# A change to a kernel

A Trainium2 kernel in raw Bass. Each change is traced through the code before it is run; then its result is given, and at the end why.

## The inputs

From the reference program:

~~~python
kernel_name = 'mk_perceiver_d1_seqx_r4_b6d09a'
~~~

The reference program's inputs, by name, type and shape:

~~~text
x: float32 [1, 128, 512]
ctx_2048: float32 [1, 12544, 512]
L0_xattn_Wq: float32 [512, 2048]
L0_xattn_Wk: float32 [512, 2048]
L0_xattn_Wv: float32 [512, 2048]
L0_xattn_Wo: float32 [2048, 512]
L0_attn_log_decay: float32 [16]
L0_attn_Wq: float32 [512, 512]
L0_attn_Wk: float32 [512, 512]
L0_attn_Wv: float32 [512, 512]
L0_attn_Wo: float32 [512, 512]
L0_attn_Wg1: float32 [512, 32]
L0_attn_Wg2: float32 [32, 512]
L0_attn_norm_w: float32 [512]
L0_ffn_w1: float32 [2048, 512]
L0_ffn_b1: float32 [2048]
L0_ffn_ln_g: float32 [2048]
L0_ffn_ln_b: float32 [2048]
L0_ffn_w2: float32 [512, 2048]
L0_ffn_b2: float32 [512]
~~~

## The kernel

This version passes the check below. Parts that the changes do not touch are left out, as marked.

~~~python
from contextlib import ExitStack
import concourse.bass as bass
from concourse import mybir
P = 128
D = 512
KC = D // P
H = 16
HD = 128
SKV = 12544
CT = 2
CW = CT * P
NCH = SKV // CW
CHW = KC * CW + CT * D
PW = CHW // H
QW = 4 * PW
F = 2048
AH = 16
AHD = D // AH
WP = 16
EPS = 1e-5
# ... lines 21 to 23 left out
BLK = 2 * P
# ... lines 25 to 30 left out
MAGIC = 1.5 * 2.0 ** 23
# ... lines 32 to 37 left out
AX = mybir.AxisListType
# ... lines 39 to 47 left out
STEPS = make_steps()
NS = len(STEPS)
def user(c, last):
    of = [k for k, (_, a, w) in enumerate(STEPS) if a <= c < a + w]
    return of[-1] if last else of[0]
# ... lines 53 to 59 left out
def window(k):
    _, a, w = STEPS[k]
# ... lines 62 to 67 left out
def block_in(k, slot):
    _, a, w = STEPS[k]
    return next(c for c in range(a, a + w) if ring_slot(c) == slot)
def perceiver_layer(nc, x_d, ctx_d, qk_d, vo_d, aw_d, wg1_d, wg2_d, w12_d, ld_d, normw_d, b1_d,
                    lng_d, lnb_d, b2_d, ident_d, diff_d, mask_d, out_d):
    es = ExitStack()
    with es:
# ... lines 75 to 78 left out
        def sem(name):
            return es.enter_context(nc.semaphore(name))
# ... lines 81 to 94 left out
        wter = sb("wter", 2 * D, BF16)
        ident = sb("ident", P)
        identb = sb("identb", P, BF16)
        ld = sb("ld", AH)
# ... lines 99 to 103 left out
        rl = sb("rl", 2)
        wabs = sb("wabs", 2 * WP)
        wsc = sb("wsc", 8)
        st = sb("st", 64)
        mhalf = sb("mhalf", AH)
# ... lines 109 to 113 left out
        tern = bulk[:, 0:WP * D].bitcast(BF16)
        b1b, lngb = (bulk[:, WP * D + n * F:WP * D + (n + 1) * F] for n in range(2))
        ring_vo = bulk[:, VO:VO + NVO * SL]
        aw_q, lnbb = (pt[:, n * 2 * F:(n + 1) * 2 * F].bitcast(F32) for n in range(2))
        b2b, nwb = wst[:, 0:D], wst[:, D:2 * D]
        aw_k, aw_v, aw_o = (nring[:, n * KC * D:(n + 1) * KC * D] for n in range(3))
        xin, x1 = (nring[:, 3 * KC * D + n * D:3 * KC * D + (n + 1) * D] for n in range(2))
# ... lines 121 to 125 left out
        ms = late[:, 8 * P:8 * P + 4 * AH]
        x2 = prob[:, 5 * D:6 * D]
# ... lines 128 to 142 left out
        def slot(k, n=1):
            return acc[:, k * D:(k + n) * D]
        def h_rows_t(n):
            return prob[:, n * D // 2:(n + 1) * D // 2].bitcast(BF16)
# ... lines 147 to 149 left out
            if n == 1:
                return bulk16[:, at:at + P]
            return bulk16[:, at:at + n * stride * SLOT].rearrange("p (n s) -> p n s", s=stride * SLOT)[:, :, 0:P]
        def t_part(c, lo):
            at = ring_slot(c) * SLOT + lo * 7 * BLK
            return bulk16[:, at:at + 7 * BLK]
        def whole_slot(ring, c):
            return ring[:, ring_slot(c) * SLOT:(ring_slot(c) + 1) * SLOT]
        def q_part(e, lo, blk=0, n=1):
            at = 2 * TRW + ((e * 2 + lo) * 7 + blk) * BLK
            return bulk16[:, at:at + n * BLK]
        def n_part(c, lo, blk):
            at = ring_slot(c) * SLOT + (lo * 7 + blk) * BLK
            return nring16[:, at:at + BLK]
        ps_s = pb("ps_s", 1024)
        ps_t = pb("ps_t", 1024)
        ps_v = pb("ps_v", 1024)
        ps_w = pb("ps_w", 1024)
        ps_u, ps_a = ps_v[:, 0:D], ps_v[:, D:2 * D]
        ps_b, ps_c = ps_w[:, 0:D], ps_w[:, D:2 * D]
        val_a, val_e = ps_v[:, D - BLK:D], ps_v[:, D:D + BLK]
# ... lines 171 to 176 stand in the diff
            return ps_s[:, D:D + cols(k)]
        def bank_e(k):
            return ps_s[:, D - cols(k):D]
        def bank_b(k):
            return ps_t[:, D - cols(k):D]
        def bank_d(k):
            return ps_t[:, D:D + cols(k)]
        def row_of(g):
            return (ps_w, ps_v)[g][:, D - BLK:D + BLK]
        def heads_of(k):
            return 2 * STEPS[k][0], 2 * STEPS[k][0] + 1
        def visit(k):
            return sum(e == STEPS[k][0] for e, _, _ in STEPS[:k])
        def alphas(k):
            return sum(visit(i) > 0 for i in range(k + 1))
        def vo_slot(f):
            return ring_vo[:, (f % NVO) * SL:(f % NVO + 1) * SL]
        def last_step(e):
            return max(k for k, step in enumerate(STEPS) if step[0] == e)
        Q_ORDER = [h for k in range(NP) for h in heads_of(k)]
        ABS_AT, QUANT_AT = 10, 50
        in_x = sem("in_x")
        in_const = sem("in_const")
        in_qk = [sem(f"in_qk{k}") for k in range(4)]
        in_vo = [sem(f"in_vo{k}") for k in range(NVO)]
        in_ctx = sem("in_ctx")
        in_nt = [sem(f"in_nt{g}") for g in range(2)]
        in_pt = [sem(f"in_pt{g}") for g in range(2)]
        in_w = [sem(f"in_w{k}") for k in range(2)]
        out_w = [sem(f"out_w{k}") for k in range(2)]
        in_tern = sem("in_tern")
        in_aw = sem("in_aw")
        in_aw2 = [sem(f"in_aw2{n}") for n in range(3)]
        in_bc = sem("in_bc")
        half_set = sem("half_set")
# ... lines 212 to 217 stand in the diff
        q_mm = sem("q_mm")
        q_cp = sem("q_cp")
        qk_mm = sem("qk_mm")
        q_even = sem("q_even")
        q_odd = sem("q_odd")
        q_sum = sem("q_sum")
        q_hi = sem("q_hi")
        q_lo = sem("q_lo")
        seeded = sem("seeded")
        t_sum = sem("t_sum")
        ctx_hi = sem("ctx_hi")
        ctx_lo = sem("ctx_lo")
        s1_done = sem("s1_done")
        s5_done = sem("s5_done")
        s6_done = sem("s6_done")
        s7_done = sem("s7_done")
        s3_done = sem("s3_done")
        s2_done = sem("s2_done")
        s4_done = sem("s4_done")
        a_copied = sem("a_copied")
        e_copied = sem("e_copied")
# ... lines 239 to 270 left out
        dec_m = sem("dec_m")
        rl_done = sem("rl_done")
        un_done = sem("un_done")
        ut_mm = sem("ut_mm")
        ut_cp = sem("ut_cp")
        o_mm = sem("o_mm")
        o_cp = sem("o_cp")
        out_mm = sem("out_mm")
        x2_done = sem("x2_done")
        p_mm = sem("p_mm")
        a_exp = sem("a_exp")
        a_silu = sem("a_silu")
        g1_cp = sem("g1_cp")
        sc_mm = sem("sc_mm")
        sc_dec = sem("sc_dec")
        ao_mm = sem("ao_mm")
        an_done = sem("an_done")
        at_mm = sem("at_mm")
        at_cp = sem("at_cp")
        ap_mm = sem("ap_mm")
        f_q = sem("f_q")
# ... lines 292 to 298 stand in the diff
        h_norm = sem("h_norm")
# ... lines 300 to 306 stand in the diff
        block = es.enter_context(nc.Block())
        def prep_at(k):
            return next((c for c in range(NCH) if SPLIT_AT[c] == k), None)
        def turned(engine, c):
            engine.wait_ge(in_nt[c % 2], 16 * (c // 2 + 1))
        def p_at(k, g, lo=0, blk=0):
            return (8 * WIN * P if g else 0) + (lo * (4, 3)[g] + blk) * cols(k)
        def pt_at(k):
            return (k % 2) * 2 * 7 * WIN * P
        def pp_part(k, lo, blk, n=1):
            at = p_at(k, blk // GROUP, lo, blk % GROUP)
            return pp[:, at:at + n * cols(k)]
        def prob_part(k, blk, n=1):
            return prob[:, (blk + 1) * cols(k):(blk + 1 + n) * cols(k)]
        def prob_of(k, g):
            return prob_part(k, (V21, V12)[g], 2)
        def scores_of(k, g):
            n = cols(k)
            return (ps_s, ps_t)[g][:, D - n:D + n]
        def nmax_of(k, g, before=0):
            at = (visit(k) - before) % 2 * H + heads_of(k)[g]
# ... lines 328 to 334 left out
        def _(sp):
# ... lines 336 to 359 left out
            sp.dma_start(ident[:, :], ident_d).then_inc(in_x, 16)
# ... lines 361 to 372 left out
            def store_w(n):
                sp.wait_ge(w_quant, n + 1)
                sp.dma_start(tern_d[n], wter[:, (n % 2) * D:(n % 2 + 1) * D]).then_inc(out_w[n % 2], 16)
# ... lines 376 to 412 left out
            sp.dma_start(ld[:, :], ld_d.rearrange("(o n) -> o n", o=1).to_broadcast([P, AH])).then_inc(in_const, 16)
            sp.dma_start(wg1[:, :], wg1_d).then_inc(in_const, 16)
            sp.dma_start(wg2[0:AHD, :], wg2_d).then_inc(in_const, 16)
# ... lines 416 to 426 left out
            for n in range(2):
                sp.wait_ge(out_w[n], 16 * WP)
                sp.dma_start(tern[:, n * WP * D:(n + 1) * WP * D].rearrange("p (n d) -> p n d", d=D),
                             tern_d[n * WP:(n + 1) * WP].rearrange("n p d -> p n d")).then_inc(in_tern, 16)
            for dst, src, n in ((nwb, normw_d, D), (b1b, b1_d, F), (lngb, lng_d, F), (lnbb, lnb_d, F), (b2b, b2_d, D)):
                sp.dma_start(dst, src.rearrange("(o n) -> o n", o=1).to_broadcast([P, n])).then_inc(in_bc, 16)
# ... lines 433 to 436 left out
        def _(pool):
            nc.gpsimd.memset(mhalf[:, :], -0.5).then_inc(half_set, 1)
            pool.wait_ge(half_set, 1)
            def rsqrt_guess(n, out, var, w):
                pool.wait_ge(lnx, n)
                nc.gpsimd.tensor_tensor(out, var, mhalf[:, 0:w], ALU.pow).then_inc(lna, 1)
            rsqrt_guess(1, st[:, 9:10], st[:, 8:9], 1)
# ... lines 444 to 446 left out
            def sum_t(j, at=None):
# ... lines 448 to 450 left out
                for dst, a, b in ((T1, B12, B11), (T2, B22, T1), (T3, B22, B12), (T4, B21, T2)):
                    nc.gpsimd.tensor_tensor(piece(stage, dst), piece(stage, a), piece(stage, b),
                                            ALU.subtract).then_inc(t_sum, 1)
                    sums_t[0] += 1
                    pool.wait_ge(t_sum, sums_t[0])
            totals = [0]
            def sums(k):
                if not visit(k):
                    return
                pool.wait_ge(al_done, alphas(k))
                h = heads_of(k)[0]
                total = lsum[:, h:h + 2]
                for b, op in ((alpha, ALU.mult), (rsum, ALU.add)):
                    nc.gpsimd.tensor_tensor(total, total, b[:, h:h + 2], op).then_inc(l_done, 1)
                    totals[0] += 1
                    pool.wait_ge(l_done, totals[0])
            sum_t(0)
            for k in range(NS):
                found = prep_at(k + 1)
                if k:
                    sums(k - 1)
                if found is not None:
                    sum_t(found, k)
                if k == ABS_AT + 2 * WP + 1:
                    pool.wait_ge(w_sum, 1)
# ... lines 476 to 485 stand in the diff
            nc.scalar.activation(xt[:, :], ps_s[:, 0:D], ACT.Copy).then_inc(ytc, 1)
            def q_copy(ii):
                act.wait_ge(q_mm, ii + 1)
                if ii:
                    act.wait_ge(qk_mm, 2 * ii)
                nc.scalar.activation(qt[:, :], ps_c[:, BLK:2 * BLK], ACT.Copy).then_inc(q_cp, 1)
            def q_out(ii):
                act.wait_ge(qk_mm, 2 * ii + 1)
                if ii >= 2:
                    act.wait_ge(q_lo, ii)
                nc.scalar.activation(q_piece(2 * ii), ps_u[:, :], ACT.Copy, scale=Q_SCALE).then_inc(q_even, 1)
            def q_hi_part(ii):
                act.wait_ge(q_sum, 4 * (ii + 1))
                nc.scalar.activation(q_part(STEPS[ii][0], 0, 0, 7), q_blocks(ii), ACT.Copy).then_inc(q_hi, 1)
            def split_hi(k):
                c = prep_at(k)
                if c is None:
                    return
                act.wait_ge(t_sum, 4 * (c + 1))
                if c >= RING:
                    turned(act, c - RING)
                nc.scalar.activation(t_part(c, 0), stage[:, 0:7 * BLK], ACT.Copy, scale=CTX_SCALE).then_inc(ctx_hi, 1)
            def exp_head(k, g):
# ... lines 509 to 516 left out
                nc.scalar.activation(prob_of(k, g), scores_of(k, g), ACT.Exp, bias=nmax_of(k, g), scale=EXP_SCALE,
                                     accum_out=total).then_inc(exp_done[g], 1)
            def hi_part(k, blk, n, sums):
# ... lines 520 to 525 left out
                nc.scalar.activation(pp_part(k, 0, blk, n), prob_part(k, blk, n), ACT.Copy, scale=P_SCALE).then_inc(hi_done, 1)
            def value_a(k):
# ... lines 528 to 530 left out
                nc.scalar.activation(val_b, val_a, ACT.Copy).then_inc(va_copied, 1)
            def value_e_u(k):
                act.wait_ge(v5_done, k + 1)
                act.wait_ge(d_done, min(k + 1 + LAG, NS))
                nc.scalar.activation(part_e[:, 0:BLK], val_e, ACT.Copy).then_inc(ve_copied, 1)
# ... lines 536 to 538 left out
                nc.scalar.activation(part_v[:, :], val_b, ACT.Copy).then_inc(vu_copied, 1)
            def step(k):
                ii = k + 2
                act.wait_ge(s1_done, k + 1)
                nc.scalar.activation(bank_b(k), bank_a(k), ACT.Copy).then_inc(a_copied, 1)
# ... lines 544 to 546 left out
                nc.scalar.activation(part_e[:, 0:cols(k)], bank_e(k), ACT.Copy).then_inc(e_copied, 1)
                act.wait_ge(s6_done, k + 1)
                nc.scalar.activation(part_u[:, 0:cols(k)], bank_b(k), ACT.Copy).then_inc(u_copied, 1)
# ... lines 550 to 573 left out
                if visit(k):
                    for g, h in enumerate(heads_of(k)):
                        last = nc.scalar.activation(alpha[:, h:h + 1], nmax_of(k, g, 1), ACT.Exp, bias=nmax_of(k, g), scale=-1.0)
                    last.then_inc(al_done, 1)
# ... lines 578 to 586 left out
                step(k)
            for f in range(H):
                act.wait_ge(ut_mm, f + 1)
                if f >= 2:
                    act.wait_ge(o_mm, f - 1)
                nc.scalar.activation(ut[:, (f % 2) * D:(f % 2 + 1) * D], ps_s[:, (f % 2) * D:(f % 2 + 1) * D],
                                     ACT.Copy).then_inc(ut_cp, 1)
                if f in (2, 3):
                    value_a(NS - 4 + f)
                    value_e_u(NS - 4 + f)
                if f == 8:
                    act.wait_ge(dec_p, 4)
                    nc.scalar.activation(decay[:, :], decay[:, :], ACT.Exp).then_inc(dec_e, 1)
            act.wait_ge(ytp, 2)
            nc.scalar.activation(slot(1), ps_t[:, 0:D], ACT.Copy).then_inc(ytc, 1)
            act.wait_ge(p_mm, 1)
            nc.scalar.activation(g1t[0:AHD, :], ps_a[0:AHD, 0:P], ACT.Copy).then_inc(g1_cp, 1)
            for n, src in enumerate((ps_s[:, 0:D], ps_s[:, D:2 * D])):
                act.wait_ge(p_mm, n + 2)
                nc.scalar.activation(slot(3 + 2 * n), src, ACT.Silu).then_inc(a_silu, 1)
            act.wait_ge(p_mm, 4)
# ... lines 608 to 637 stand in the diff
            def link(ins):
                chain[0] += 1
                ins.then_inc(dve, 1)
# ... lines 641 to 651 stand in the diff
                link(nc.vector.tensor_tensor(r, r, tmp, ALU.mult))
            def layer_norm(src, dst):
                link(nc.vector.bn_stats(st[:, 0:6], src))
                link(nc.vector.bn_aggr(st[:, 6:8], st[:, 0:6]))
                nc.vector.tensor_scalar(st[:, 8:9], st[:, 7:8], EPS, None, ALU.add).then_inc(lnx, 1)
                refine(st[:, 9:10], st[:, 8:9], st[:, 10:11])
                nc.vector.tensor_scalar(dst, src, st[:, 6:7], st[:, 9:10], ALU.subtract, ALU.mult).then_inc(ydone, 1)
            v.wait_ge(in_x, 32)
            link(nc.vector.tensor_copy(identb[:, :], ident[:, :]))
            layer_norm(xin0, y0)
            def q_out(ii):
                v.wait_ge(qk_mm, 2 * ii + 2)
                if ii >= 2:
                    v.wait_ge(q_lo, ii)
                nc.vector.tensor_scalar(q_piece(2 * ii + 1), ps_a[:, :], Q_SCALE, None, ALU.mult).then_inc(q_odd, 1)
            def q_four_sums(ii):
                v.wait_ge(q_even, ii + 1)
                v.wait_ge(q_odd, ii + 1)
                a21, a22, a11, a12, s1, s2, s3, s4 = (q32(ii)[:, n * BLK:(n + 1) * BLK]
                                                      for n in (0, 1 + A22, 1 + A11, 1 + A12, 1 + S1, 1 + S2, 1 + S3, 1 + S4))
                nc.vector.tensor_tensor(s1, a21, a22, ALU.add).then_inc(q_sum, 1)
                nc.vector.tensor_tensor(s3, a11, a21, ALU.subtract).then_inc(q_sum, 1)
                v.wait_ge(q_sum, 4 * ii + 1)
                nc.vector.tensor_tensor(s2, s1, a11, ALU.subtract).then_inc(q_sum, 1)
                v.wait_ge(q_sum, 4 * ii + 3)
                nc.vector.tensor_tensor(s4, a12, s2, ALU.subtract).then_inc(q_sum, 1)
            def q_lo_part(ii):
                v.wait_ge(q_hi, ii + 1)
                nc.vector.tensor_tensor(q_part(STEPS[ii][0], 1, 0, 7), q_blocks(ii), q_part(STEPS[ii][0], 0, 0, 7),
                                        ALU.subtract).then_inc(q_lo, 1)
            PIECES = ((0, 3), (3, 2), (5, 2))
            def split_lo(k, n):
# ... lines 684 to 688 left out
                nc.vector.scalar_tensor_tensor(t_part(c, 1)[:, at:at + m], stage[:, at:at + m], CTX_SCALE,
                                               t_part(c, 0)[:, at:at + m], ALU.mult, ALU.subtract).then_inc(ctx_lo, 1)
            maxima = [0]
            def add_and_max(k, g):
                dst, a, b, done = ((bank_e(k), bank_e(k), part_u, e_done), (bank_d(k), bank_b(k), part_e, d_done))[g]
                if g == 0:
                    v.wait_ge(mx_done, maxima[0])
                nc.vector.tensor_tensor_reduce(dst, a, b[:, 0:cols(k)], 1.0, (mx[:, 0:1], LOWEST)[g], ALU.add, ALU.max,
                                               accum_out=mx[:, 2 + g:3 + g]).then_inc(done, 1)
            def max_head(k, g):
                nc.vector.reduce_max(mx[:, g:g + 1], (bank_a, bank_b)[g](k), AX.X).then_inc(mx_done, 1)
                maxima[0] += 1
            def nm_head(k, g):
                v.wait_ge((e_done, d_done)[g], k + 1)
                if g:
                    v.wait_ge(mx_done, maxima[0])
                    link(nc.vector.tensor_tensor(mx[:, 3:4], mx[:, 1:2], mx[:, 3:4], ALU.max))
                whole = mx[:, 2 + g:3 + g]
                if visit(k):
                    nc.vector.scalar_tensor_tensor(nmax_of(k, g), whole, -EXP_SCALE, nmax_of(k, g, 1), ALU.mult,
                                                   ALU.min).then_inc(nm_done[g], 1)
                else:
                    nc.vector.tensor_scalar(nmax_of(k, g), whole, -EXP_SCALE, None, ALU.mult).then_inc(nm_done[g], 1)
            def prob_sum(k, n):
                dst, a, b, op = ((S1, V21, V22, ALU.add), (S3, V21, V11, ALU.subtract),
                                 (S2, S1, V11, ALU.subtract), (S4, S2, V12, ALU.subtract))[n]
# ... lines 715 to 724 left out
                nc.vector.tensor_tensor(prob_part(k, dst), prob_part(k, a), prob_part(k, b), op).then_inc(p_sum, 1)
            def lo_part(k, blk, n, place):
                v.wait_ge(hi_done, 5 * k + place)
                nc.vector.scalar_tensor_tensor(pp_part(k, 1, blk, n), prob_part(k, blk, n), P_SCALE, pp_part(k, 0, blk, n),
                                               ALU.mult, ALU.subtract).then_inc(lo_done, 1)
            def add_values(k, g):
# ... lines 731 to 734 left out
                if visit(k):
                    nc.vector.scalar_tensor_tensor(acc_of(h), acc_of(h), alpha[:, h:h + 1], row_of(g), ALU.mult,
                                                   ALU.add).then_inc(acc_done[g], 1)
                else:
                    nc.vector.tensor_copy(acc_of(h), row_of(g)).then_inc(acc_done[g], 1)
            def value_sum_d(k):
# ... lines 741 to 744 left out
                nc.vector.tensor_tensor(val_d, val_b, part_e[:, 0:BLK], ALU.subtract).then_inc(vd_done, 1)
            def value_sum_e(k):
                v.wait_ge(v3_done, k + 1)
                v.wait_ge(vu_copied, k + 1)
                nc.vector.tensor_tensor(val_e, part_v[:, :], val_e, ALU.subtract).then_inc(ve_done, 1)
            def quant(k, m):
# ... lines 751 to 754 left out
                if m == 0:
                    v.wait_ge(in_w[n % 2], 16 * (WP + n // 2 + 1))
                    nc.vector.tensor_scalar(piece, piece, wsc[:, 4 + n // WP:5 + n // WP], MAGIC, ALU.mult, ALU.add).then_inc(w_step, 1)
                elif m == 1:
                    v.wait_ge(w_step, 2 * n + 1)
                    nc.vector.tensor_scalar(piece, piece, -MAGIC, 1.0, ALU.add, ALU.min).then_inc(w_step, 1)
                else:
# ... lines 762 to 764 left out
                    nc.vector.tensor_scalar(wter[:, (n % 2) * D:(n % 2 + 1) * D], piece, -1.0, None, ALU.max).then_inc(w_quant, 1)
            def step(k):
# ... lines 767 to 787 left out
                if k == ABS_AT + 2 * WP + 1:
                    v.wait_ge(w_abs, 2 * WP)
                    nc.vector.tensor_reduce(wsc[:, 0:2], wabs[:, :].rearrange("p (m n) -> p m n", m=2), AX.X,
                                            ALU.add).then_inc(w_sum, 1)
                if k == QUANT_AT - 1:
                    v.wait_ge(w_all, 1)
                    link(nc.vector.tensor_scalar(wsc[:, 6:8], wsc[:, 2:4], 1.0 / (F * D), 1e-5, ALU.mult, ALU.max))
                    link(nc.vector.reciprocal(wsc[:, 4:6], wsc[:, 6:8]))
# ... lines 796 to 825 left out
            def norm_head(f):
# ... lines 827 to 831 left out
                nc.vector.reciprocal(rl[:, f % 2:f % 2 + 1], lsum[:, h:h + 1]).then_inc(rl_done, 1)
# ... lines 833 to 835 left out
                nc.vector.tensor_scalar(un[:, (f % 2) * D:(f % 2 + 1) * D], acc_of(h), rl[:, f % 2:f % 2 + 1],
                                        1.0 / (P_SCALE * CTX_SCALE), ALU.mult, ALU.mult).then_inc(un_done, 1)
            def o_copy(f):
# ... lines 839 to 841 left out
                nc.vector.tensor_copy(ot[:, (f % 3) * P:(f % 3 + 1) * P], ps_t[:, (f % 2) * D:(f % 2) * D + P]).then_inc(o_cp, 1)
# ... lines 843 to 850 left out
            for f in range(H):
# ... lines 852 to 856 left out
                    value_sum_d(k)
                    value_sum_e(k)
                    add_values(k, 1)
                    add_values(k, 0)
                if 4 <= f < 8:
                    v.wait_ge(in_const, 16 * 5)
                    nc.vector.tensor_tensor(dec3[:, f - 4], diff3, ld3[:, f - 4].to_broadcast([P, 4, P]), ALU.mult).then_inc(dec_p, 1)
                elif 10 <= f < 14:
                    v.wait_ge(dec_e, 1)
                    nc.vector.tensor_tensor(dec3[:, f - 10], dec3[:, f - 10], mask3, ALU.mult).then_inc(dec_m, 1)
            v.wait_ge(out_mm, H)
            v.wait_ge(in_xr, 16)
            link(nc.vector.tensor_tensor(x1[:, :], ps_u[:, :], xin[:, :], ALU.add))
            layer_norm(x1[:, :], slot(0))
            v.wait_ge(dec_m, 4)
            for j in range(4):
                v.wait_ge(sc_mm, j + 1)
                src = (ps_s[:, 0:D], ps_s[:, D:2 * D], ps_t[:, 0:D], ps_t[:, D:2 * D])[j]
                nc.vector.tensor_tensor(slot(8 + j), src, decay[:, j * D:(j + 1) * D], ALU.mult).then_inc(sc_dec, 1)
            v.wait_ge(a_exp, 1)
            v.wait_ge(ao_mm, 1)
# ... lines 878 to 884 stand in the diff
            nc.vector.tensor_tensor(slot(14).rearrange("p (h e) -> p h e", h=AH),
# ... lines 886 to 938 stand in the diff
            h_stats(2)
            h_stats(3)
            link(nc.vector.bn_aggr(st[:, 6:8], st[:, 24:48]))
            nc.vector.tensor_scalar(st[:, 8:9], st[:, 7:8], EPS, None, ALU.add).then_inc(lnx, 1)
            for n in range(4):
                last = nc.vector.scalar_tensor_tensor(slot(n), slot(4 + n), st[:, 6:7], lngb[:, n * D:(n + 1) * D],
                                                      ALU.subtract, ALU.mult)
            link(last)
            refine(st[:, 9:10], st[:, 8:9], st[:, 10:11])
            for n in range(4):
                nc.vector.scalar_tensor_tensor(slot(n), slot(n), st[:, 9:10], lnbb[:, n * D:(n + 1) * D], ALU.mult,
                                               ALU.add).then_inc(h_norm, 1)
            v.wait_ge(h_norm, 2)
            nc.vector.tensor_reduce(st[:, 48:49], slot(0, 2), AX.X, ALU.max, apply_absolute_value=True)
            v.wait_ge(h_sq, 4)
            link(nc.vector.tensor_reduce(st[:, 16:17], st[:, 20:24], AX.X, ALU.add))
            nc.vector.tensor_scalar(st[:, 12:13], st[:, 16:17], 1.0 / F, EPS, ALU.mult, ALU.add).then_inc(lnx, 1)
# ... lines 956 to 966 stand in the diff
        @block.tensor
        def _(pe):
            mm = nc.tensor.matmul
            def transposes(dst, src, n, idn):
                for k in range(n):
                    last = nc.tensor.transpose(dst[:, k * P:(k + 1) * P], src[:, k * P:(k + 1) * P], idn[:, :])
                return last
            pe.wait_ge(dve, 1)
            for bank in (ps_t[:, 0:D], ps_b):
                for c in range(KC):
                    mm(bank[:, c * P:(c + 1) * P], identb[:, :], identb[:, :], start=(c == 0), stop=(c == KC - 1), skip_group_check=True)
            pe.wait_ge(ydone, 1)
            transposes(ps_s, y0, KC, ident).then_inc(ytp, 1)
            pe.wait_ge(ytc, 1)
            def q_heads(ii):
                if ii >= 5:
                    pe.wait_ge(acc_done[0], ii - 4)
                for i in (2 * ii, 2 * ii + 1):
                    w = qk_slot(i)
                    pe.wait_ge(in_qk[qk_place(i)[0]], 16 * qk_place(i)[1])
                    for c in range(KC):
                        last = mm(ps_c[:, BLK + (i % 2) * HD:BLK + (i % 2 + 1) * HD], w[:, c * HD:(c + 1) * HD], xt[:, c * P:(c + 1) * P],
                                  start=(c == 0), stop=(c == KC - 1), skip_group_check=True)
                last.then_inc(q_mm, 1)
            def q_prime(i):
# ... lines 992 to 997 left out
                for c in range(KC):
                    last = mm((ps_u, ps_a)[i % 2][:, c * P:(c + 1) * P], w[:, D + c * P:D + (c + 1) * P],
                              qt[:, (i % 2) * HD:(i % 2 + 1) * HD], start=True, stop=True)
                last.then_inc(qk_mm, 1)
            def product(k, dst, a, b, first, last):
                e = STEPS[k][0]
                for c in range(2):
                    for qlo, tlo in ((0, 0), (0, 1), (1, 0)):
                        at = 0
                        for run in window(k)[1]:
                            n = run[2]
                            out = dst[:, at:at + n * P]
                            ins = mm(out if n == 1 else out.rearrange("p (n m) -> p n m", m=P),
                                     q_part(e, qlo, a)[:, c * P:(c + 1) * P], t_moving(k, run, tlo, b, c),
                                     start=(first and c == 0 and qlo == 0 and tlo == 0 and at == 0),
                                     stop=(last and c == 1 and qlo == 1 and at + n * P == cols(k)), skip_group_check=True)
                            at += n * P
                return ins
            def value_product(k, dst, a, b, first, last):
                w = STEPS[k][2]
                g = a // GROUP
                for n, slot in enumerate(window(k)[0]):
                    c = block_in(k, slot)
                    for plo, clo in ((0, 0), (0, 1), (1, 0)):
                        tile = pt_at(k) + p_at(k, g, plo, a % GROUP) + n * P
                        ins = mm(dst, pt[:, tile:tile + P], n_part(c, clo, b), start=(first and n == 0 and plo == 0 and clo == 0),
                                 stop=(last and n == w - 1 and plo == 1), skip_group_check=True)
                return ins
            def values(k):
                _, lowest, w = STEPS[k]
# ... lines 1028 to 1054 left out
            def step(k):
                _, a, w = STEPS[k]
# ... lines 1057 to 1089 left out
            def turn(f):
# ... lines 1091 to 1094 left out
                transposes(ps_s[:, (f % 2) * D:(f % 2 + 1) * D], un[:, (f % 2) * D:(f % 2 + 1) * D], KC, ident).then_inc(ut_mm, 1)
            def finish(f):
# ... lines 1097 to 1102 left out
                for c in range(KC):
                    half = (c + 2) % KC
                    last = mm(ps_t[:, (f % 2) * D:(f % 2) * D + HD], w[:, half * HD:(half + 1) * HD],
                              ut[:, (f % 2) * D + c * P:(f % 2) * D + (c + 1) * P], start=(c == 0), stop=(c == KC - 1))
                last.then_inc(o_mm, 1)
            def add_out(f):
                w = vo_slot(f)
                pe.wait_ge(o_cp, f + 1)
                mm(ps_u[:, :], ot[:, (f % 3) * P:(f % 3 + 1) * P], w[:, D:2 * D], start=(f == 0), stop=(f == H - 1),
                   skip_group_check=True).then_inc(out_mm, 1)
            turn(0)
            turn(1)
            finish(0)
            for f in range(1, H):
                if f + 1 < H:
                    turn(f + 1)
                finish(f)
                if f in (1, 2):
                    values(NS - 3 + f)
                if f == 3:
                    pe.wait_ge(acc_done[1], NS)
                    pe.wait_ge(acc_done[0], NS)
                    add_out(0)
                if f == 4:
                    add_out(1)
                if f >= 4:
# ... lines 1129 to 1138 stand in the diff
            yt = slot(1)
            for c in range(KC):
                last = mm(ps_a[0:AHD, 0:P], wg1[:, c * AHD:(c + 1) * AHD], yt[:, c * P:(c + 1) * P], start=(c == 0),
                          stop=(c == KC - 1))
            last.then_inc(p_mm, 1)
            for n, (w, s) in enumerate(((aw_q, in_aw), (aw_k, in_aw2[0]))):
                pe.wait_ge(s, 16)
                for e in range(KC):
                    for c in range(KC):
                        last = mm(ps_s[:, n * D + e * P:n * D + (e + 1) * P], w[:, c * D + e * P:c * D + (e + 1) * P],
                                  yt[:, c * P:(c + 1) * P], start=(c == 0), stop=(c == KC - 1))
                last.then_inc(p_mm, 1)
            pe.wait_ge(g1_cp, 1)
            mm(ps_b[:, :], g1t[0:AHD, :], wg2[0:AHD, :], start=True, stop=True).then_inc(p_mm, 1)
            pe.wait_ge(in_aw2[1], 16)
            for c in range(KC):
                last = mm(ps_a[:, :], yt[:, c * P:(c + 1) * P], aw_v[:, c * D:(c + 1) * D], start=(c == 0),
# ... lines 1156 to 1168 stand in the diff
                for e in range(4):
                    h = 4 * e + j
                    last = mm(ps_u[:, h * AHD:(h + 1) * AHD], slot(8 + j)[:, e * P:(e + 1) * P],
# ... lines 1172 to 1180 stand in the diff
                last = mm(ps_c[:, :], slot(1)[:, c * P:(c + 1) * P], aw_o[:, c * D:(c + 1) * D], start=False,
# ... lines 1182 to 1211 stand in the diff
            last.then_inc(f2_mm, 1)
def kernel(x, ctx_2048, L0_xattn_Wq, L0_xattn_Wk, L0_xattn_Wv, L0_xattn_Wo, L0_attn_log_decay, L0_attn_Wq,
           L0_attn_Wk, L0_attn_Wv, L0_attn_Wo, L0_attn_Wg1, L0_attn_Wg2, L0_attn_norm_w, L0_ffn_w1, L0_ffn_b1,
           L0_ffn_ln_g, L0_ffn_ln_b, L0_ffn_w2, L0_ffn_b2):
    import numpy as np
    import concourse.bacc as bacc
    from concourse.bass_utils import run_bass_kernel_spmd
    def rows(w):
        n, m = w.shape[0] // P, w.shape[1]
        return w.reshape(n, P, m).transpose(1, 0, 2).reshape(P, n * m)
    ctx = np.asarray(ctx_2048).reshape(NCH, CT, P, D)
    ctx_t = ctx.reshape(NCH, CW, KC, P).transpose(0, 3, 2, 1).reshape(NCH, P, KC * CW)
    ctx_n = ctx.transpose(0, 2, 1, 3).reshape(NCH, P, CT * D)
    packed = np.concatenate([ctx_t, ctx_n], axis=2).reshape(NCH, P, 4, QW).transpose(0, 2, 1, 3)
    def heads(w):
        return np.asarray(w).reshape(KC, P, H, HD).transpose(2, 1, 0, 3).reshape(H, P, KC * HD)
    wk_t = np.asarray(L0_xattn_Wk).T.reshape(H, HD, D)
    wo = np.asarray(L0_xattn_Wo).reshape(H, HD, D)
    s, t = np.arange(P)[:, None], np.arange(P)[None, :]
    w1 = rows(np.asarray(L0_ffn_w1).T).reshape(P, WP, D).transpose(1, 0, 2)
    w2 = np.asarray(L0_ffn_w2).T.reshape(WP, P, D)
    arrays = {
# ... lines 1234 to 1247 left out
        "ident": np.eye(P, dtype=np.float32),
# ... lines 1249 to 1261 left out
~~~

## The check

Each version is built for the chip and then run in the instruction-level simulator with its race detector on. The run must end, and the outputs must be finite and agree with the reference within bounds. A version can fail by a data race, a semaphore race, a deadlock, NaN or inf, wrong values, a read of memory that it has not written, or a refusal by the build. The simulator fills memory that was never written with NaN and refuses most reads of bytes that still belong to an earlier tile.

## Change 1, to the kernel above

~~~diff
--- before.py
+++ after.py
@@ -171,6 +171,10 @@
         val_b, val_d = ps_w[:, D - BLK:D], ps_w[:, D:D + BLK]
         def h_turned(n):
             return (ps_t, ps_s)[n // 2][:, (n % 2) * D:(n % 2) * D + D // 2].bitcast(BF16)
+        def h_bank(n):
+            return (ps_s, ps_t)[n // 2][:, (n % 2) * D:(n % 2 + 1) * D]
+        def h_bits(n):
+            return slot(12 + n // 2)[:, (n % 2) * D // 2:(n % 2 + 1) * D // 2].bitcast(BF16)
         def cols(k):
             return STEPS[k][2] * P
         def bank_a(k):
@@ -212,6 +216,11 @@
         dve = sem("dve")
         lnx = sem("lnx")
         lna = sem("lna")
+        ms_inv = sem("ms_inv")
+        ms_root = sem("ms_root")
+        h_seed = sem("h_seed")
+        f2_b = sem("f2_b")
+        x2_read = sem("x2_read")
         ydone = sem("ydone")
         ytp = sem("ytp")
         ytc = sem("ytc")
@@ -292,7 +301,6 @@
         f_tp = sem("f_tp")
         f_tc = sem("f_tc")
         h_mm = sem("h_mm")
-        h_done = sem("h_done")
         h_exp = sem("h_exp")
         h_silu = sem("h_silu")
         h_gelu = sem("h_gelu")
@@ -300,7 +308,7 @@
         h_sq = sem("h_sq")
         f2_q = sem("f2_q")
         f2_tp = sem("f2_tp")
-        f2_tc = sem("f2_tc")
+        f2_tc = [sem(f"f2_tc{g}") for g in range(2)]
         f2_mm = sem("f2_mm")
         res = sem("res")
         stored = sem("stored")
@@ -476,10 +484,9 @@
                     nc.gpsimd.partition_all_reduce(wsc[:, 2:4], wsc[:, 0:2], P, bass.bass_isa.ReduceOp.add).then_inc(w_all, 1)
             sums(NS - 1)
             rsqrt_guess(2, st[:, 9:10], st[:, 8:9], 1)
-            rsqrt_guess(3, ms[:, 2 * AH:3 * AH], ms[:, AH:2 * AH], AH)
-            for n in range(4, 8):
-                k = 9 if n % 2 == 0 else 13
-                rsqrt_guess(n, st[:, k:k + 1], st[:, k - 1:k], 1)
+            rsqrt_guess(3, st[:, 9:10], st[:, 8:9], 1)
+            rsqrt_guess(4, st[:, 9:10], st[:, 8:9], 1)
+            rsqrt_guess(5, st[:, 13:14], st[:, 12:13], 1)
         @block.scalar
         def _(act):
             act.wait_ge(ytp, 1)
@@ -608,30 +615,39 @@
             nc.scalar.activation(slot(12), ps_b[:, :], ACT.Tanh, scale=0.5).then_inc(a_exp, 1)
             act.wait_ge(p_mm, 5)
             nc.scalar.activation(slot(7), ps_a[:, :], ACT.Silu).then_inc(a_silu, 1)
-            nc.scalar.activation(rl[0:1, 0:1], mhalf[0:1, 0:1], ACT.Gelu)
+            nc.scalar.activation(rl[0:1, 0:1], ident[0:1, 0:1], ACT.Sqrt)
+            act.wait_ge(ms_inv, 1)
+            nc.scalar.activation(ms[:, 2 * AH:3 * AH], ms[:, 3 * AH:4 * AH], ACT.Sqrt).then_inc(ms_root, 1)
+            nc.scalar.activation(rl[0:1, 1:2], mhalf[0:1, 0:1], ACT.Gelu)
             act.wait_ge(at_mm, 1)
             nc.scalar.activation(slot(1), ps_t[:, 0:D], ACT.Copy).then_inc(at_cp, 1)
-            act.wait_ge(ap_mm, 1)
+            act.wait_ge(x2_read, 1)
             nc.scalar.activation(x2[:, :], ps_c[:, :], ACT.Copy).then_inc(x2_done, 1)
             act.wait_ge(f_tp, 1)
             nc.scalar.activation(prob[:, :].bitcast(BF16)[:, 0:D], ps_a[:, 0:D // 2].bitcast(BF16), ACT.Copy).then_inc(f_tc, 1)
             def h_tanh(n):
-                act.wait_ge(h_done, n + 1)
-                nc.scalar.activation(slot(8 + n), slot(n), ACT.Tanh, scale=0.5).then_inc(h_exp, 1)
+                act.wait_ge(h_mm, n + 1)
+                act.wait_ge(h_seed, 4)
+                nc.scalar.activation(slot(8 + n), h_bank(n), ACT.Tanh, scale=st[:, 50:51]).then_inc(h_exp, 1)
             h_tanh(0)
             h_tanh(1)
             for n in range(4):
                 act.wait_ge(h_silu, n + 1)
-                nc.scalar.activation(slot(4 + n), slot(8 + n), ACT.Gelu, scale=0.5).then_inc(h_gelu, 1)
+                nc.scalar.activation(slot(4 + n), slot(8 + n), ACT.Gelu, scale=st[:, 50:51]).then_inc(h_gelu, 1)
                 if n < 2:
                     h_tanh(n + 2)
             for n in range(4):
                 act.wait_ge(h_norm, n + 1)
                 nc.scalar.activation(slot(8 + n), slot(n), ACT.Square, accum_out=st[:, 20 + n:21 + n]).then_inc(h_sq, 1)
-            for n in range(4):
+            def h_round(n):
+                act.wait_ge(f2_q, n + 1)
+                nc.scalar.activation(h_bits(n), slot(n), ACT.Copy, bias=-MAGIC).then_inc(f2_b, 1)
+            h_round(0)
+            h_round(1)
+            for n in range(2):
                 act.wait_ge(f2_tp, n + 1)
-                nc.scalar.activation(h_rows_t(n), h_turned(n),
-                                     ACT.Copy).then_inc(f2_tc, 1)
+                nc.scalar.activation(h_rows_t(n), h_turned(n), ACT.Copy).then_inc(f2_tc[0], 1)
+                h_round(n + 2)
         @block.vector
         def _(v):
             chain = [0]
@@ -641,11 +657,12 @@
                 v.wait_ge(dve, chain[0])
             guesses = [0]
             def refine(r, var, tmp):
-                guesses[0] += 1
-                v.wait_ge(lna, guesses[0])
                 if var.shape[1] == 1:
+                    guesses[0] += 1
+                    v.wait_ge(lna, guesses[0])
                     link(nc.vector.scalar_tensor_tensor(tmp, r, var, r, ALU.mult, ALU.mult))
                 else:
+                    v.wait_ge(ms_root, 1)
                     link(nc.vector.tensor_tensor(tmp, r, r, ALU.mult))
                     link(nc.vector.tensor_tensor(tmp, tmp, var, ALU.mult))
                 link(nc.vector.tensor_scalar(tmp, tmp, -0.5, 1.5, ALU.mult, ALU.add))
@@ -878,7 +895,8 @@
             link(nc.vector.scalar_tensor_tensor(slot(13), slot(12), 1.0, ps_u[:, :], ALU.add, ALU.mult))
             link(nc.vector.tensor_tensor(slot(14), slot(13), slot(13), ALU.mult))
             link(nc.vector.tensor_reduce(ms[:, 0:AH], slot(14).rearrange("p (h e) -> p h e", h=AH), AX.X, ALU.add))
-            nc.vector.tensor_scalar(ms[:, AH:2 * AH], ms[:, 0:AH], 0.25 / AHD, EPS, ALU.mult, ALU.add).then_inc(lnx, 1)
+            link(nc.vector.tensor_scalar(ms[:, AH:2 * AH], ms[:, 0:AH], 0.25 / AHD, EPS, ALU.mult, ALU.add))
+            nc.vector.reciprocal(ms[:, 3 * AH:4 * AH], ms[:, AH:2 * AH]).then_inc(ms_inv, 1)
             v.wait_ge(in_bc, 16 * 5)
             nc.vector.scalar_tensor_tensor(slot(13), slot(13), 0.5, nwb, ALU.mult, ALU.mult)
             refine(ms[:, 2 * AH:3 * AH], ms[:, AH:2 * AH], ms[:, 0:AH])
@@ -886,53 +904,44 @@
                                     slot(13).rearrange("p (h e) -> p h e", h=AH),
                                     ms[:, 2 * AH:3 * AH].rearrange("p (h o) -> p h o", o=1).to_broadcast([P, AH, AHD]),
                                     ALU.mult).then_inc(an_done, 1)
-            v.wait_ge(x2_done, 1)
-            def row_factors(w, both):
-                refine(st[:, 13:14], st[:, 12:13], st[:, 10:11])
-                if both:
-                    link(nc.vector.tensor_tensor(st[:, 14:15], st[:, 9:10], st[:, 13:14], ALU.mult))
-                f = st[:, 14:15] if both else st[:, 13:14]
+            def row_factors(f):
                 link(nc.vector.tensor_scalar(st[:, 17:18], st[:, 17:18], f, 1e-5, ALU.mult, ALU.max))
                 link(nc.vector.reciprocal(st[:, 18:19], st[:, 17:18]))
                 link(nc.vector.tensor_scalar(st[:, 18:19], st[:, 18:19], 127.0, f, ALU.mult, ALU.mult))
-            def to_8_bits(y, dst, ready):
+            def to_8_bits(y):
                 link(nc.vector.tensor_scalar(y, y, st[:, 18:19], MAGIC, ALU.mult, ALU.add))
-                link(nc.vector.tensor_scalar(y, y, MAGIC + 127.0, MAGIC - 128.0, ALU.min, ALU.max))
-                nc.vector.tensor_scalar(dst, y, -MAGIC, None, ALU.add).then_inc(ready, 1)
+                return nc.vector.tensor_scalar(y, y, MAGIC + 127.0, MAGIC - 128.0, ALU.min, ALU.max)
             def back_factor(w):
                 link(nc.vector.tensor_scalar(st[:, 19:20], st[:, 17:18], 1.0 / 127.0, wsc[:, 6 + w:7 + w], ALU.mult,
                                              ALU.mult))
             y = slot(0)
-            link(nc.vector.bn_stats(st[:, 0:6], x2[:, :]))
+            v.wait_ge(ap_mm, 1)
+            link(nc.vector.bn_stats(st[:, 0:6], ps_c[:, :]))
             link(nc.vector.bn_aggr(st[:, 6:8], st[:, 0:6]))
-            nc.vector.tensor_scalar(st[:, 8:9], st[:, 7:8], EPS, None, ALU.add).then_inc(lnx, 1)
-            link(nc.vector.tensor_scalar(y, x2[:, :], st[:, 6:7], None, ALU.subtract))
+            nc.vector.tensor_scalar(st[:, 8:9], st[:, 7:8], 1.0 + EPS, EPS * EPS, ALU.mult, ALU.add).then_inc(lnx, 1)
+            nc.vector.tensor_scalar(y, ps_c[:, :], st[:, 6:7], None, ALU.subtract).then_inc(x2_read, 1)
+            v.wait_ge(x2_read, 1)
+            link(nc.vector.tensor_reduce(st[:, 17:18], y, AX.X, ALU.max, apply_absolute_value=True))
             refine(st[:, 9:10], st[:, 8:9], st[:, 10:11])
-            link(nc.vector.scalar_tensor_tensor(st[:, 12:13], st[:, 9:10], st[:, 7:8], st[:, 9:10], ALU.mult, ALU.mult))
-            nc.vector.tensor_scalar(st[:, 12:13], st[:, 12:13], EPS, None, ALU.add).then_inc(lnx, 1)
-            link(nc.vector.tensor_reduce(st[:, 17:18], y, AX.X, ALU.max, apply_absolute_value=True))
-            row_factors(0, True)
-            to_8_bits(y, slot(2)[:, 0:D // 2].bitcast(BF16), f_q)
+            row_factors(st[:, 9:10])
+            link(to_8_bits(y))
+            nc.vector.tensor_scalar(slot(2)[:, 0:D // 2].bitcast(BF16), y, -MAGIC, None, ALU.add).then_inc(f_q, 1)
             back_factor(0)
-            def h_in(n):
-                v.wait_ge(h_mm, n + 1)
-                src = (ps_s[:, 0:D], ps_s[:, D:2 * D], ps_t[:, 0:D], ps_t[:, D:2 * D])[n]
-                nc.vector.scalar_tensor_tensor(slot(n), src, st[:, 19:20], b1b[:, n * D:(n + 1) * D], ALU.mult,
-                                               ALU.add).then_inc(h_done, 1)
+            link(nc.vector.reciprocal(st[:, 51:52], st[:, 19:20]))
+            link(nc.vector.tensor_scalar(st[:, 50:51], st[:, 19:20], 0.5, None, ALU.mult))
+            v.wait_ge(f_tp, 1)
+            for n in range(4):
+                nc.vector.tensor_scalar(h_bank(n), b1b[:, n * D:(n + 1) * D], st[:, 51:52], None, ALU.mult).then_inc(h_seed, 1)
             def h_silu_of(n):
                 v.wait_ge(h_exp, n + 1)
-                nc.vector.scalar_tensor_tensor(slot(8 + n), slot(8 + n), 1.0, slot(n), ALU.add,
+                nc.vector.scalar_tensor_tensor(slot(8 + n), slot(8 + n), 1.0, h_bank(n), ALU.add,
                                                ALU.mult).then_inc(h_silu, 1)
             def h_stats(n):
                 v.wait_ge(h_gelu, n + 1)
                 link(nc.vector.bn_stats(st[:, 24 + 6 * n:30 + 6 * n], slot(4 + n)))
-            h_in(0)
-            h_in(1)
             h_silu_of(0)
-            h_in(2)
             h_silu_of(1)
             h_stats(0)
-            h_in(3)
             h_silu_of(2)
             h_stats(1)
             h_silu_of(3)
@@ -956,11 +965,16 @@
             v.wait_ge(h_norm, 4)
             link(nc.vector.tensor_reduce(st[:, 49:50], slot(2, 2), AX.X, ALU.max, apply_absolute_value=True))
             link(nc.vector.tensor_tensor(st[:, 17:18], st[:, 48:49], st[:, 49:50], ALU.max))
-            row_factors(1, False)
+            refine(st[:, 13:14], st[:, 12:13], st[:, 10:11])
+            row_factors(st[:, 13:14])
             for n in range(4):
-                to_8_bits(slot(n), slot(12 + n // 2)[:, (n % 2) * D // 2:(n % 2 + 1) * D // 2].bitcast(BF16), f2_q)
+                to_8_bits(slot(n)).then_inc(f2_q, 1)
             back_factor(1)
+            v.wait_ge(x2_done, 1)
             link(nc.vector.tensor_tensor(slot(14), x2[:, :], b2b, ALU.add))
+            for n in (2, 3):
+                v.wait_ge(f2_tp, n + 1)
+                nc.vector.tensor_copy(h_rows_t(n), h_turned(n)).then_inc(f2_tc[1], 1)
             v.wait_ge(f2_mm, 1)
             nc.vector.scalar_tensor_tensor(slot(15), ps_c[:, :], st[:, 19:20], slot(14), ALU.mult,
                                            ALU.add).then_inc(res, 1)
@@ -1129,10 +1143,10 @@
                     add_out(f - 2)
             add_out(H - 2)
             add_out(H - 1)
-            def keep_warm(n):
-                for _ in range(n):
-                    mm(ps_s[:, 0:D], identb[:, :], wter[:, 0:D], start=True, stop=True)
-            keep_warm(14)
+            def keep_warm(n, *banks):
+                for i in range(n):
+                    mm(banks[i % len(banks)], identb[:, :], wter[:, 0:D], start=True, stop=True)
+            keep_warm(14, ps_s[:, 0:D])
             pe.wait_ge(ydone, 2)
             transposes(ps_t, acc, KC, ident).then_inc(ytp, 1)
             pe.wait_ge(ytc, 2)
@@ -1156,13 +1170,13 @@
                           stop=(c == KC - 1))
             last.then_inc(p_mm, 1)
             pe.wait_ge(a_silu, 2)
-            for j in range(4):
-                dst = (ps_s, ps_s, ps_t, ps_t)[j]
-                for e in range(4):
-                    last = mm(dst[:, (j % 2) * D + e * P:(j % 2) * D + (e + 1) * P],
+            for e in range(4):
+                for j in range(4):
+                    last = mm(h_bank(j)[:, e * P:(e + 1) * P],
                               slot(5)[AHD * j:AHD * (j + 1), e * P:(e + 1) * P],
                               slot(3)[AHD * j:AHD * (j + 1), e * P:(e + 1) * P], start=True, stop=True)
-                last.then_inc(sc_mm, 1)
+                    if e == 3:
+                        last.then_inc(sc_mm, 1)
             pe.wait_ge(a_silu, 3)
             for j in range(4):
                 pe.wait_ge(sc_dec, j + 1)
@@ -1172,9 +1186,10 @@
                               slot(7)[:, h * AHD:(h + 1) * AHD], start=True, stop=True)
             last.then_inc(ao_mm, 1)
             mm(ps_c[:, :], ident[:, :], x1[:, :], start=True, stop=False)
-            keep_warm(16)
+            keep_warm(16, ps_s[:, 0:D])
             pe.wait_ge(an_done, 1)
             transposes(ps_t, slot(14), KC, ident).then_inc(at_mm, 1)
+            keep_warm(2, ps_s[:, 0:D])
             pe.wait_ge(at_cp, 1)
             pe.wait_ge(in_aw2[2], 16)
             for c in range(KC):
@@ -1182,30 +1197,30 @@
                           stop=(c == KC - 1))
             last.then_inc(ap_mm, 1)
             def second(n):
-                pe.wait_ge(f2_tc, n + 1)
+                pe.wait_ge(f2_tc[n // 2], n % 2 + 1)
                 for k in range(4):
                     c = 4 * n + k
                     last = mm(ps_c[:, :], h_rows_t(n)[:, k * P:(k + 1) * P], tern[:, WP * D + c * D:WP * D + (c + 1) * D],
                               start=(c == 0), stop=(c == WP - 1), skip_group_check=True)
                 return last
-            keep_warm(28)
+            keep_warm(20, h_bank(0), h_bank(1), h_bank(2), h_bank(3))
             pe.wait_ge(f_q, 1)
             transposes(ps_a[:, 0:D // 2].bitcast(BF16), slot(2)[:, 0:D // 2].bitcast(BF16), KC, identb).then_inc(f_tp, 1)
+            keep_warm(2, ps_b)
             pe.wait_ge(f_tc, 1)
             pe.wait_ge(in_tern, 32)
             rows_t = prob[:, :].bitcast(BF16)
             for n in range(4):
+                pe.wait_ge(h_seed, n + 1)
                 for c in range(KC):
-                    dst = (ps_s, ps_s, ps_t, ps_t)[n]
-                    last = mm(dst[:, (n % 2) * D:(n % 2 + 1) * D], rows_t[:, c * P:(c + 1) * P],
-                              tern[:, c * F + n * D:c * F + (n + 1) * D], start=(c == 0), stop=(c == KC - 1))
+                    last = mm(h_bank(n), rows_t[:, c * P:(c + 1) * P], tern[:, c * F + n * D:c * F + (n + 1) * D],
+                              start=False, stop=(c == KC - 1), skip_group_check=True)
                 last.then_inc(h_mm, 1)
             pe.wait_ge(h_norm, 1)
-            keep_warm(24)
+            keep_warm(24, ps_s[:, 0:D])
             for n in range(4):
-                pe.wait_ge(f2_q, n + 1)
-                src = slot(12 + n // 2)[:, (n % 2) * D // 2:(n % 2 + 1) * D // 2].bitcast(BF16)
-                transposes(h_turned(n), src, 4, identb).then_inc(f2_tp, 1)
+                pe.wait_ge(f2_b, n + 1)
+                transposes(h_turned(n), h_bits(n), 4, identb).then_inc(f2_tp, 1)
                 if n:
                     second(n - 1)
             last = second(3)
~~~

### Trace

1. The diff, in order.
- `h_bank(n)` gives ps_s halves then ps_t halves; `h_bits(n)` gives bf16 halves of slots 12 and 13.
- Semaphores ms_inv, ms_root, h_seed, f2_b, x2_read are added; h_done goes; f2_tc becomes two.
- Pool: five rsqrt guesses instead of seven.
- ACT: dummy Sqrt, a real Sqrt over ms, dummy Gelu into `rl[0:1, 1:2]`, x2 copy behind x2_read, tanh from `h_bank(n)` with scale `st[:, 50:51]`, `h_round`, two transposed copies.
- DVE: `refine` split, ms reciprocal, statistics straight from ps_c, one combined factor, seeds in PSUM, two transposed copies.
- PE: `keep_warm` over banks, score loop swapped, h matmuls with `start=False`.

2. Guess counts. lnx increments are layer_norm (1), layer_norm on x1 (2), the new `st[:, 8:9]` (3), the h norm `st[:, 8:9]` (4), and `st[:, 12:13]` (5). Pool serves st 9 for 2, 3 and 4 and st 13 for 5. Every one-column `refine` adds one to `guesses`: 1, 2, 3, 4, 5. The ms `refine` takes the other branch and consumes no lna. The counts agree.

3. The ms path. `ms[:, AH:2*AH]` is linked, then reciprocal writes columns 48..63 of the 64-column ms and increments ms_inv. ACT waits for it, writes columns 32..47, and increments ms_root; `refine` waits for that. Root of the reciprocal plus one Newton step gives rsqrt. Could ACT block? ms_inv needs a_exp, sc_dec and ao_mm; PE reaches ao_mm from a_silu 3, all issued by ACT earlier. at_mm comes after an_done, hence after ms_root. No cycle.

4. The dummies. Sqrt reads `ident[0:1, 0:1]`, value 1; ident is ordered for ACT through in_x, ydone and ytp. Does writing `rl[0:1, 1:2]` race with DVE's rl use at f=15? ACT waited ut_mm 16, and `turn` transposes the un rows that DVE produced from rl, so those reads have finished.

5. Score loop. Order is now e outer, j inner. Operand partitions start at 32j, so j is the row tile; the Skill's PSUM page warns against two row tiles writing one bank. j=0..3 go to ps_s low, ps_s high, ps_t low, ps_t high: one bank each. At e=3, sc_mm rises 1, 2, 3, 4 for j=0..3. When DVE sees 1, bank 0 has all four quarters, and PE is in other banks. Each quarter is a complete start=True product, so cleared bits lose nothing.

6. ps_c readers. DVE waits ap_mm, runs bn_stats (linked), then subtracts with x2_read. ACT waits x2_read before its copy, so the two engines do not meet in that bank. The next PE write of ps_c is `second(0)`. It follows f_tc, whose ACT instruction comes after the x2 copy; ACT is a strict FIFO, and the passing code's `last.then_inc(al_done, 1)` covers an earlier activation likewise. DVE adds x2 only behind x2_done.

7. The combined factor. Old product: r1 = (v+e)^-1/2 and r2 = (v/(v+e)+e)^-1/2. Their product is (v + e*v + e*e)^-1/2. The new line forms v*(1+EPS)+EPS*EPS. The same value. st 17 is linked before `row_factors`; `to_8_bits(y)` is linked before the bf16 write.

8. Do the seeds survive? `keep_warm(20, ...)` hits each of four banks five times with start=True, 128 partitions, 512 columns, so all written-bits are set. The skill's PSUM page says vector writes leave bits alone and that a later matmul without first_mm adds where the bit is set. Then f_tp transposes touch only ps_a, and `keep_warm(2, ps_b)` only ps_b. DVE waits f_tp, which is issued after the twenty matmuls, so no warm-up overwrites a seed. PE waits h_seed n+1 before bank n: for n=0 DVE may be writing bank 1 while PE writes bank 0, separate banks; n=3 waits 4. `start=False` on all c adds to the seed.

9. Were the four banks free for the warm-up? sc_dec 4 covers the DVE reads; at_cp covers ACT's ps_t read; both are waited for earlier on PE. ps_b's reader, the a_exp tanh, precedes an_done.

10. Scale algebra. Bank holds acc + b1/f with f = st 19, and st 50 is 0.5*f. tanh(st50*bank) equals tanh(h/2); (tanh+1)*bank*st50 equals silu(h), which Gelu takes. st 50 and st 51 are linked before the seeds, and h_seed 4 lets ACT read st 50. `back_factor(1)` rewrites st 19 only; st 50 has no later writer.

11. Collisions in the h phase. ACT waits h_mm n+1 and h_seed 4, so no seed is in progress. DVE reads bank n after h_exp n+1, when ACT has moved to another bank. keep_warm(24) in ps_s low waits h_norm 1, after silu 3 and tanh 3. `h_silu_of` has only one PSUM input.

12. Rounding. `to_8_bits(slot(n))` links its first op, and its clamp raises f2_q. DVE waited h_sq 4, so Square has finished reading slot(n). ACT adds -MAGIC as the affine bias: exact integers in -128..127, which bf16 holds. Slots 12 and 13 have no live reader left.

13. Final pipeline. PE: f2_b 1, transpose 0; f2_b 2, transpose 1; second(0) needs f2_tc[0] 1. ACT: rounds 0, 1, f2_tp 1, copy 0, round 2, f2_tp 2, copy 1, round 3. PE: f2_b 3, transpose 2, second(1) needs f2_tc[0] 2; f2_b 4, transpose 3, second(2) needs f2_tc[1] 1; second(3) needs 2. DVE supplies those after f2_tp 3 and 4. No cycle. Copies for 2 and 3 read ps_s halves in separate banks. h_rows_t covers prob columns 0..1023; x2 lies at 2560..3071. h_rows_t(0) overwrites rows_t only after h_mm 4.

14. Weighing. The riskiest access is the accumulate onto DVE seeds; the twenty start=True matmuls plus `v.wait_ge(f_tp, 1)` and `pe.wait_ge(h_seed, n + 1)` close it. A small doubt remains over the immediate bias on an ACT Copy; the Trainium skill's formula func(scale*in+bias) supports it. The forecast is a pass.

Verdict before the run: it passes the check (chance of passing: 87 in 100).

### Result

The version passed the check. It also gave the right result on a Trainium2 chip.

## Why change 1 passed

A near version failed with a data race:

~~~text
PsumBankConflict: PSUM bank conflict (core 0): Activation READ(ps_w) and the earlier DVE READ(ps_w) both use PSUM bank 7, partitions 0-31, and nothing orders them: the earlier instruction is DVE instruction #3374 and engine Activation is only synchronized with DVE instructions through #3373.
Prior Instruction I-17588 : DVE BNStats wait:S[ap_mm]>=1 out=[dt.float32@st_set:[[64, 128], [1, 6]]] in=[dt.float32@ps_w_set+512:[[1024, 128], [1, 512]]]  update:S[dve]++1
Current Instruction I-10152 : ACT Activation wait:S[ap_mm]>=1 out=[dt.float32@prob_set+2560:[[3072, 128], [1, 512]]] in=[dt.float32@ps_w_set+512:[[1024, 128], [1, 512]], 0, 1, 0] func=ActivationFunctionType.Copy  update:S[x2_done]++1
~~~

From that version to this one:

~~~diff
--- before.py
+++ after.py
@@ -221,4 +221,5 @@
         h_seed = sem("h_seed")
         f2_b = sem("f2_b")
+        x2_read = sem("x2_read")
         ydone = sem("ydone")
         ytp = sem("ytp")
@@ -621,5 +622,5 @@
             act.wait_ge(at_mm, 1)
             nc.scalar.activation(slot(1), ps_t[:, 0:D], ACT.Copy).then_inc(at_cp, 1)
-            act.wait_ge(ap_mm, 1)
+            act.wait_ge(x2_read, 1)
             nc.scalar.activation(x2[:, :], ps_c[:, :], ACT.Copy).then_inc(x2_done, 1)
             act.wait_ge(f_tp, 1)
@@ -919,6 +920,6 @@
             link(nc.vector.bn_aggr(st[:, 6:8], st[:, 0:6]))
             nc.vector.tensor_scalar(st[:, 8:9], st[:, 7:8], 1.0 + EPS, EPS * EPS, ALU.mult, ALU.add).then_inc(lnx, 1)
-            v.wait_ge(x2_done, 1)
-            link(nc.vector.tensor_scalar(y, x2[:, :], st[:, 6:7], None, ALU.subtract))
+            nc.vector.tensor_scalar(y, ps_c[:, :], st[:, 6:7], None, ALU.subtract).then_inc(x2_read, 1)
+            v.wait_ge(x2_read, 1)
             link(nc.vector.tensor_reduce(st[:, 17:18], y, AX.X, ALU.max, apply_absolute_value=True))
             refine(st[:, 9:10], st[:, 8:9], st[:, 10:11])
@@ -970,4 +971,5 @@
                 to_8_bits(slot(n)).then_inc(f2_q, 1)
             back_factor(1)
+            v.wait_ge(x2_done, 1)
             link(nc.vector.tensor_tensor(slot(14), x2[:, :], b2b, ALU.add))
             for n in (2, 3):
~~~

The easiest place to break was the bank holding `ps_c`. Change 1 makes DVE take its statistics straight from `ps_c`, while ACT still copies the same bank into `x2`. The skill's PSUM page says two engines in one bank and quadrant collide, reads against reads included.

The near version shows this. Its ACT Copy and its DVE BNStats both waited only for `ap_mm` >= 1, and the message names that pair on bank 7, synchronized only through DVE #3373, one short of #3374. In this version the last DVE read, the subtract, carries `.then_inc(x2_read, 1)`, and ACT starts behind `act.wait_ge(x2_read, 1)`. `bn_stats` is linked earlier on DVE, so both DVE reads are finished. The later add of `x2` has its own `v.wait_ge(x2_done, 1)`.

The second risk is the accumulation onto DVE seeds. By the PSUM page, a matmul without first_mm adds only where the written bit is set, and vector writes do not set it. The twenty `start=True` warm-ups cover each of the four banks five times with 512 columns. `v.wait_ge(f_tp, 1)` puts the seeds after them, and `pe.wait_ge(h_seed, n + 1)` puts each product after its seed.

The trace in hindsight. The forecast was right. Step 6 decided it: it found the shared bank and the `x2_read` order, the very pair the near version's message names. Step 8 closed the other real risk, the written bits under the seeds. Step 4 rests on left-out lines, since the wait of `turn` on the `un` rows is not printed. The pass settles the doubt in step 14: the immediate `bias=-MAGIC` on an ACT Copy builds and gives right values, and the separate chip run was right too.

To carry over. When a change makes a second engine read a PSUM bank directly instead of an SBUF copy, check that a semaphore raised by one engine's last read holds back the other, even if both only read. Where matmuls accumulate onto a vector-written seed, check that earlier matmuls set the bits on every seeded column.
